# A change to a kernel

A Trainium2 kernel in raw Bass. Each change is traced through the code before it is run; then its result is given, and at the end why.

## The inputs

From the reference program:

~~~python
kernel_name = 'mk_xattn_seq_d2_seqx_r4_08a0d3'
~~~

The reference program's inputs, by name, type and shape:

~~~text
x: float32 [16, 512, 256]
ctx_768: float32 [16, 64, 192]
L0_xattn_Wqkv: float32 [256, 768]
L0_xattn_Wproj_sa: float32 [256, 256]
L0_xattn_bproj_sa: float32 [256]
L0_xattn_g1: float32 [256]
L0_xattn_b1: float32 [256]
L0_xattn_Wq_ca: float32 [256, 256]
L0_xattn_Wkv_ca: float32 [192, 512]
L0_xattn_Wproj_ca: float32 [256, 256]
L0_xattn_bproj_ca: float32 [256]
L0_xattn_g2: float32 [256]
L0_xattn_b2: float32 [256]
L0_xattn_Wff1: float32 [256, 1024]
L0_xattn_bff1: float32 [1024]
L0_xattn_Wff2: float32 [1024, 256]
L0_xattn_bff2: float32 [256]
L0_xattn_g3: float32 [256]
L0_xattn_b3: float32 [256]
L1_xattn_W_proj: float32 [192, 256]
L1_xattn_b_proj: float32 [256]
L1_xattn_g_state: float32 [256]
L1_xattn_beta_state: float32 [256]
L1_xattn_g_input: float32 [256]
L1_xattn_beta_input: float32 [256]
L1_xattn_g_out: float32 [256]
L1_xattn_beta_out: float32 [256]
L1_xattn_W_u: float32 [512, 256]
L1_xattn_b_u: float32 [256]
L1_xattn_W_r: float32 [512, 256]
L1_xattn_b_r: float32 [256]
L1_xattn_W_n: float32 [512, 256]
L1_xattn_b_n: float32 [256]
~~~

## The kernel

This version passes the check below. Parts that the changes do not touch are left out, as marked.

~~~python
import concourse.bass as bass
from concourse import mybir
from contextlib import ExitStack
def build(nc, x, ctx_768, l0_wqkv, l0_wproj_sa, l0_bproj_sa, l0_g1, l0_b1, l0_wq_ca, l0_wkv_ca, l0_wproj_ca,
          l0_bproj_ca, l0_g2, l0_b2, l0_wff1, l0_bff1, l0_wff2, l0_bff2, l0_g3, l0_b3, l1_w_proj, l1_b_proj,
          l1_g_state, l1_beta_state, l1_g_input, l1_beta_input, l1_g_out, l1_beta_out, l1_w_u, l1_b_u, l1_w_r,
          l1_b_r, l1_w_n, l1_b_n, out):
    f32 = mybir.dt.float32
    f32r = mybir.dt.float32r
    bf16 = mybir.dt.bfloat16
    ALU = mybir.AluOpType
    ACT = mybir.ActivationFunctionType
    AX = mybir.AxisListType
    B, T, D = x.shape
    C, DC = ctx_768.shape[1:]
    DFF = l0_wff1.shape[1]
    P = 128
    H = 16
    DH = D // H
    NT = T // P
    NF = D // P
    NFF = DFF // P
# ... lines 23 to 26 left out
    NP = H // 2
    QW = 32
    EPS = 1e-5
    ATT_SCALE = float(DH) ** -0.5
    ROUTE_SCALE = float(D) ** -0.5
    MASKED = -1e30
    SA_K = 3 * DH
    SA_KM = SA_K + 2
    CA_K = 6 * DH
    CA_KM = CA_K + 4
    es = ExitStack()
    with es:
        def sb(name, shape, dt=f32):
            return es.enter_context(nc.sbuf_tensor(name, shape, dt))
# ... lines 41 to 46 left out
        wff2 = sb("wff2", [P, NFF, D])
        wtok = sb("wtok", [P, NC, D])
        w_u = sb("w_u", [P, 2 * NF, D])
        w_r = sb("w_r", [P, 2 * NF, D])
        w_n = sb("w_n", [P, 2 * NF, D])
# ... lines 52 to 56 left out
        bff1 = sb("bff1", [P, NFF])
# ... lines 58 to 62 left out
        def col(name, f):
            return cols[:, COLS.index(name), f:f + 1]
# ... lines 65 to 67 left out
        maskT_bf = sb("maskT_bf", [P, P], bf16)
        neg_half = sb("neg_half", [P, NT])
        mark = sb("mark", [P, 1])
# ... lines 71 to 80 stand in the diff
        psnT = sb("psnT", [P, NF, T])
        parts = sb("parts", [P, 2, NF, T], f32r)
        part_hi, part_lo = parts[:, 0, :, :], parts[:, 1, :, :]
# ... lines 84 to 86 left out
        q2_st = sb("q2_st", [P, NP, T], f32r)
# ... lines 88 to 92 left out
        gT = sb("gT", [P, NFF, T])
# ... lines 94 to 105 left out
        rmax = sb("rmax", [P, 2 * NT])
        rden = sb("rden", [P, 2 * NT])
        route = sb("route", [P, NT, C])
        routeT = sb("routeT", [P, 2, P])
        gates = sb("gates", [P, 4, NF, T])
        xT, t_r, t_u, cand = (gates[:, k, :, :] for k in range(4))
        probs2 = gates[:, :, :, :].rearrange("p k f t -> p (k f) t")
        routed = cand.rearrange("p a (b d) -> p (a b) d", d=D)
        y_sb = t_r.rearrange("p a (b d) -> p (a b) d", d=D)
        d_q = nc.dram_tensor("d_q", [2, D, T], f32, kind="Internal").ap()
        d_k = nc.dram_tensor("d_k", [2, D, T], f32, kind="Internal").ap()
        d_q2 = nc.dram_tensor("d_q2", [2, D, T], f32, kind="Internal").ap()
        d_k2 = nc.dram_tensor("d_k2", [2, D, C], f32, kind="Internal").ap()
        bank = [es.enter_context(nc.psum_tensor(f"bank{k}", [P, 512], f32)) for k in range(3)]
        acc = [es.enter_context(nc.psum_tensor("acc0", [P, 512], f32))]
        wide = [es.enter_context(nc.psum_tensor(f"wide{k}", [P, 2, 512], f32)) for k in range(2)]
        MAX_UNITS = []
        for qb in range(NT):
            per = T // ((qb + 1) * P)
            MAX_UNITS += [(qb, h, per) for h in range(0, H, 2 * per)]
        ST_UNITS = [(g, kb, pr) for g in range(NG) for kb in range(NT) for pr in range(2)]
        def steps_of(text):
            words = [w.split(".") for w in text.split()]
            return [(w[0][0], w[0][1:], int(w[1]) if len(w) > 1 else 0) for w in words]
        NS = NG * NT
        NMAX = len(MAX_UNITS)
        def attend(lo, hi):
            steps = []
            for st in range(lo, hi):
                steps += [("A", "st", st)] if st < NS else []
                steps += [("A", "pv", st - 1)] if st else []
                if st and st % NT == 0:
                    steps += [("A", "norm", st // NT - 1)]
            return steps
# ... lines 140 to 185 stand in the diff
            ("q_hi_done", NF), ("k_hi_done", NF), ("q_lo_done", NF), ("k_lo_done", NF),
            ("q_hi_out", 16 * NF), ("q_lo_out", 16 * NF), ("k_hi_out", 16 * NF), ("k_lo_out", 16 * NF),
            ("q2_hi_out", 16 * NF), ("q2_lo_out", 16 * NF), ("k2_hi_out", 16), ("k2_lo_out", 16),
# ... lines 189 to 195 left out
            ("q2_hi_done", NF), ("q2_lo_done", NF),
            ("max2_done", NT), ("nm2_hi_done", 1), ("nm2_lo_done", 1), ("nmT2_done", 1), ("max2_stacked", 64),
            ("exp2_done", NP // 2), ("pv2_turned", NG), ("sum2_inv", NG), ("pv2_divided", NG), ("att2_done", NG), ("x2_done", 2),
# ... lines 199 to 211 stand in the diff
            "k": [(("k", f), ("k_lo_done", f + 1)) for f in range(NF)],
            "v": [(("v", i), ("v_done", i + 1)) for i in range(2)],
            "negm": [(("negmT", 0), ("nmT_done", 1))],
            "ctxT": [(("ctxT", 0), ("ctxT_done", 1))],
            "k2": [(("k2", 0), ("k2_lo_done", 1))],
# ... lines 217 to 220 left out
            "q2": [(("q2", f), ("q2_lo_done", f + 1)) for f in range(NF)],
# ... lines 222 to 224 left out
            "route": [(("route", 0), ("rexp_done", NT))],
            "psnT": [(("psnT", f), ("psn_done", f + 1)) for f in range(NF)],
            "routeT": [(("routeT", 0), ("routeT_done", 1))],
            "routed": [(("routed", i), ("routed_done", 2 * i + 2)) for i in range(2)],
            "innT": [(("innT", f), ("inn_done", f + 1)) for f in range(NF)],
            "new": [(("new", i), ("fin_norm", 2 * i + 2)) for i in range(2)],
        }
        for g in range(NG):
            BANK_OF["pv2", g] = [(("pv2", g), ("pv2_turned", g + 1))]
# ... lines 234 to 247 stand in the diff
        WIDE_OF.update({("max2", t): [(("max2", t), ("max2_done", t + 1))] for t in range(NT)})
        WIDE_OF.update({("st2", u): [(("st2", u), ("exp2_done", u + 1))] for u in range(NP // 2)})
        BY_STEPS = {("pv", g): ("pv_used", NT * (g + 1)) for g in range(NG)}
        PLACE = {}
        LAST = {}
        FILLS = {}
        for ring, tiles, of in (("bank", bank, BANK_OF), ("acc", acc, ACC_OF), ("wide", wide, WIDE_OF)):
            for phase, (_, steps) in PHASES.items():
                k = 0
                for stage, name, i in steps:
                    for use, reader in of.get((name, i), of.get(name, []) if i == 0 else []):
                        before = LAST.get((phase, ring, k))
                        fills = FILLS.get((phase, ring, k), 0) + (use not in BY_STEPS)
                        PLACE[phase, use] = (ring, k, before, fills)
                        FILLS[phase, ring, k] = fills
                        LAST[phase, ring, k] = (stage, *reader)
                        k = (k + 1) % len(tiles)
            for k in range(len(tiles)):
                sem(f"{ring}_full{k}", FILLS["loop", ring, k])
        TILES = {"bank": bank, "acc": acc, "wide": wide}
        class Now:
            def __init__(self):
                self.phase, self.j = "fill0", 0
            def batch(self, stage):
                return self.j, min(PHASES[self.phase][0] + AHEAD[stage], B)
        def free(pe, now, b, use):
            ring, k, before, _ = PLACE[now.phase, use]
            if before is not None:
                stage, name, c = before
                pe.wait_ge(S[name], n(name, now.batch(stage), c))
            else:
                names = []
                for phase in BEFORE[now.phase]:
                    while (phase, ring, k) not in LAST and BEFORE[phase]:
                        phase = BEFORE[phase][0]
# ... lines 283 to 288 stand in the diff
            ring, k, _, _ = PLACE[now.phase, use]
            return S[BY_STEPS[use][0]] if use in BY_STEPS else S[f"{ring}_full{k}"]
        def full(eng, now, use):
            ring, k, _, fills = PLACE[now.phase, use]
            if use in BY_STEPS:
                name, c = BY_STEPS[use]
                eng.wait_ge(S[name], n(name, now.batch("A"), c))
            else:
                j = PHASES[now.phase][0]
# ... lines 298 to 304 stand in the diff
        def run(eng, now, steps):
# ... lines 306 to 312 stand in the diff
                                steps[name](now.batch(stage), i)
                    now.j = 0
                else:
                    for stage, name, i in order:
                        if name in steps:
                            steps[name](now.batch(stage), i)
# ... lines 319 to 329 left out
        def _(sp):
# ... lines 331 to 334 left out
            with nc.allow_non_contiguous_dma(reason="vectors over features, once"):
                for i, v in enumerate(cols_dram):
# ... lines 337 to 341 left out
            for dst, w in ((wqkv, l0_wqkv), (wq_ca, l0_wq_ca), (wff1, l0_wff1), (wff2, l0_wff2), (w_u, l1_w_u),
                           (w_r, l1_w_r), (w_n, l1_w_n)):
# ... lines 344 to 347 left out
            assert sum(loads) == N_LOAD
            sp.wait_ge(zeroed, N_ZERO)
            for dst, w, bias in ((wproj_sa, l0_wproj_sa, l0_bproj_sa), (wproj_ca, l0_wproj_ca, l0_bproj_ca)):
                wv = w.rearrange("(g j d) n -> j d g n", j=HG, d=DH)
                for j in range(HG):
                    sp.dma_start(dst[j * QW:j * QW + DH, :, :], wv[j]).then_inc(pads_in, 16)
                sp.dma_start(dst[DH:DH + 1, 0, :], bias.rearrange("(a n) -> a n", a=1)).then_inc(pads_in, 16)
            now = Now()
            def load_p(b, _):
                if now.phase != "fill0":
                    sp.wait_ge(S["h1"], n("h1", b, 0))
                sp.dma_start(x_ln[:, :, :], x_v[b[0] + b[1]]).then_inc(S["x_in"], 16)
            def load_a(b, _):
                if now.phase != "fill1":
                    sp.wait_ge(S["ctxT_done"], n("ctxT_done", b, 0))
                for half in range(2):
                    sp.dma_start(ctx_sb[half * C:half * C + C, :], ctx_768[b[0] + b[1]]).then_inc(S["ctx_in"], 16)
                if now.phase != "fill1":
                    sp.wait_ge(S["x1_done"], n("x1_done", b, 0))
                sp.dma_start(x_res[:, :, :], x_v[b[0] + b[1]]).then_inc(S["x_res_in"], 16)
            def parts_out(b, name, dram):
                for f in range(NF):
                    for p, part in enumerate(("hi", "lo")):
# ... lines 371 to 374 left out
            def stack(b, name, dram, slots, dst, base_odd):
                for p, part in enumerate(("hi", "lo")):
                    out_sem = f"{name}_{part}_out"
                    sp.wait_ge(S[out_sem], n(out_sem, b, 16 * NF))
                    src = dram[p].rearrange("(m e d) t -> e d m t", e=2, d=DH)
                    for slot, of in enumerate(slots):
                        if of == p:
                            for e in range(2):
                                row = e * base_odd + slot * DH
                                sp.dma_start(dst[row:row + DH, :, :].bitcast(f32), src[e])\
                                  .then_inc(S[f"{name}_stacked"], 16)
            def stack_a(b, _):
                stack(b, "q", d_q, (0, 0, 1), q_st, P // 2)
                stack(b, "k", d_k, (0, 1, 0), k_st, P // 2)
            def k2_out(b, _):
                for p, part in enumerate(("hi", "lo")):
# ... lines 391 to 398 stand in the diff
                    src = d_k2[p].rearrange("(m e d) c -> e d m c", e=2, d=DH)
                    for slot, of in enumerate((0, 1, 0)):
                        if of == p:
                            for e in range(2):
                                row = e * 3 * DH + slot * DH
                                for half in range(2):
                                    sp.dma_start(k2_st[row:row + DH, 4 * half:4 * half + 4, e * C:e * C + C].bitcast(f32),
                                                 src[e][:, 4 * half:4 * half + 4, :]).then_inc(S["k2_stacked"], 16)
# ... lines 407 to 412 left out
            run(sp, now, {
                "load_p": load_p, "load_a": load_a,
# ... lines 415 to 421 stand in the diff
        @block.gpsimd
        def _(pool):
# ... lines 424 to 427 left out
            pool.memset(neg_half[:, :], -0.5).then_inc(consts, 1)
            pool.wait_ge(zeroed, N_ZERO)
            pool.affine_select(out=ident[:, :], in_=ident[:, :], compare_op=ALU.not_equal, fill=1.0, base=0,
                               pattern=[[-1, P]], channel_multiplier=1).then_inc(consts, 1)
            pool.affine_select(out=ident_bf[:, :], in_=ident_bf[:, :], compare_op=ALU.not_equal, fill=1.0, base=0,
                               pattern=[[-1, P]], channel_multiplier=1).then_inc(consts, 1)
            pool.affine_select(out=mask_bf[:, :], in_=mask_bf[:, :], compare_op=ALU.is_ge, fill=MASKED, base=0,
                               pattern=[[-1, P]], channel_multiplier=1).then_inc(consts, 1)
            pool.affine_select(out=maskT_bf[:, :], in_=maskT_bf[:, :], compare_op=ALU.is_ge, fill=MASKED, base=0,
                               pattern=[[1, P]], channel_multiplier=-1).then_inc(consts, 1)
# ... lines 438 to 446 stand in the diff
                for t in range(NT):
                    last = pool.tensor_tensor(xs[:, t, :], xs[:, t, :], bff2_row[:, :], ALU.add)
                last.then_inc(S["x2b_done"], 1)
            def finish(b, _):
                pool.wait_ge(S["fin_norm"], n("fin_norm", b, NT))
                for t in range(NT):
                    last = pool.tensor_tensor(y_sb[:, t, :], y_sb[:, t, :], gout_row[:, :], ALU.mult)
                last.then_inc(S["gained"], 1)
                pool.wait_ge(S["gained"], n("gained", b, 1))
                for t in range(NT):
                    last = pool.tensor_tensor(y_sb[:, t, :], y_sb[:, t, :], bout_row[:, :], ALU.add)
                last.then_inc(S["y_done"], 1)
                pool.wait_ge(S["y_done"], n("y_done", b, 1))
# ... lines 460 to 466 stand in the diff
        def _(act):
            act.wait_ge(w_in, N_LOAD)
# ... lines 469 to 488 left out
            def values(b, _):
                for i in range(2):
                    ps = full(act, now, ("v", i))
                    for t in range(2):
                        last = act.activation(v_sa[:, 2 * i + t, :, 0:DH],
# ... lines 494 to 499 left out
            def keys2_high(b, _):
                ps = full(act, now, ("k2", 0))
                act.activation(k2_hi[:, :, :], ps[:, 0:NF * C].rearrange("p (f c) -> p f c", f=NF), ACT.Copy)\
                   .then_inc(S["k2_hi_done"], 1)
            def values2(b, _):
                ps = full(act, now, ("v2", 0))
                for e in range(2):
                    rows = slice(e * C, e * C + C)
                    act.activation(v_ca[rows, :, e * QW:e * QW + DH],
                                   ps[rows, 0:D].rearrange("p (t e d) -> p e t d", e=2, d=DH)[:, e], ACT.Copy)\
# ... lines 510 to 520 left out
            def exps(b, st):
                kb = st % NT
                for pr in range(2):
                    ps = full(act, now, ("st", 2 * st + pr))
                    if st >= 2:
                        act.wait_ge(S["pv_used"], n("pv_used", b, st - 1))
                    act.activation(probs[:, st % 2, 2 * pr:2 * pr + 2, kb * P:T], ps[:, :, 0:T - kb * P], ACT.Exp,
# ... lines 528 to 534 stand in the diff
            def gelu(b, f):
                ps = full(act, now, ("ff1", f))
                act.activation(gT[:, f, :], ps[:, :], ACT.Gelu, bias=bff1[:, f:f + 1]).then_inc(S["gelu_done"], 1)
# ... lines 538 to 541 left out
            def route_exps(b, _):
                ps = full(act, now, ("route", 0))
                act.wait_ge(S["rbias_done"], n("rbias_done", b, 1))
                for t in range(NT):
                    act.activation(route[:, t, :], ps[:, t * C:t * C + C], ACT.Exp, bias=rmax[:, NT + t:NT + t + 1],
                                   scale=ROUTE_SCALE).then_inc(S["rexp_done"], 1)
            def route_turned(b, _):
                ps = full(act, now, ("routeT", 0))
                act.activation(routeT[:, :, :], ps[:, 0:2 * P].rearrange("p (i c) -> p i c", i=2), ACT.Copy)\
                   .then_inc(S["routeT_done"], 1)
            def gate(i, use, dst, done):
                def step(b, f):
                    ps = full(act, now, (use, f))
                    act.activation(dst[:, f, :], ps[:, :], ACT.Tanh, scale=0.5, bias=half_bias[:, i, f:f + 1])\
                       .then_inc(S[done], 1)
                return step
            def candidate(b, f):
                ps = full(act, now, ("n", f))
                act.activation(cand[:, f, :], ps[:, :], ACT.Tanh, bias=col("b_n", f)).then_inc(S["cand_done"], 1)
            run(act, now, {
                "ln1T": turned("ln1T", hT_a, "h1", "g1", "b1"),
                "q": high("q", None), "k": high("k", "q"), "q2": high("q2", "k"),
                "v": values, "ctxT": ctx_turned, "k2": keys2_high, "v2": values2, "tokT": tokens_turned,
                "ln2T": turned("ln2T", hT, "h2", "g2", "b2"),
                "ln3T": turned("ln3T", hT, "h3", "g3", "b3"),
                "psnT": turned("psnT", psnT, "psn_done", "g_state", "beta_state"),
                "innT": turned("innT", hT, "inn_done", "g_input", "beta_input"),
# ... lines 569 to 575 stand in the diff
            dve.memset(k_st[:, :, :].bitcast(f32), 1.0).then_inc(consts_dve, 1)
            dve.memset(k2_st[:, :, :].bitcast(f32), 0.0).then_inc(consts_dve, 1)
            dve.wait_ge(consts_dve, 2)
# ... lines 579 to 583 left out
            dve.memset(v_sa[:, :, :, DH:DH + 1], 1.0).then_inc(consts_dve, 1)
            dve.memset(v_ca[0:C, :, DH:DH + 1], 1.0).then_inc(consts_dve, 1)
            dve.memset(v_ca[C:2 * C, :, QW + DH:QW + DH + 1], 1.0).then_inc(consts_dve, 1)
            dve.wait_ge(w_in, N_LOAD)
            dve.tensor_scalar(half_bias[:, 0, :], cols[:, COLS.index("b_r"), :], 0.5, None, ALU.mult)\
               .then_inc(consts_dve, 1)
# ... lines 590 to 602 stand in the diff
                    for t in range(NT):
                        if ln == "fin" and t % 2 == 0:
                            full(dve, now, ("new", t // 2))
                        dve.bn_stats(stats[:, t, :], src(t))
                    dve.drain()
                    for t in range(NT):
                        dve.bn_aggr(mv[:, t, :], stats[:, t, :]).then_inc(S[f"{ln}_var"], 1)
                    dve.wait_ge(S[f"{ln}_var"], n(f"{ln}_var", b, NT))
# ... lines 611 to 616 stand in the diff
                        dve.tensor_scalar(dst[:, t, :], src(t), mv[:, t, 0:1], rstd[:, t:t + 1], ALU.subtract, ALU.mult)\
                           .then_inc(S[f"{ln}_norm"], 1)
                return step
# ... lines 620 to 630 left out
            def keys2_low(b, _):
                ps = full(dve, now, ("k2", 0))
# ... lines 633 to 638 left out
            def maximum(b, u):
                qb, h, per = MAX_UNITS[u]
                w = (qb + 1) * P
                ps = full(dve, now, ("max", u))
                dve.tensor_reduce(negm[:, qb, h:h + 2 * per].rearrange("p (m e) -> p e m", e=2),
                                  ps[:, :, 0:per * w].rearrange("p a (h w) -> p a h w", w=w), AX.X, ALU.max,
# ... lines 645 to 660 left out
            def normalise(use, pvT, att, names):
                blocked, inverted, divided, done = names
                def step(b, g):
# ... lines 664 to 669 left out
                    dve.reciprocal(inv[:, :], blocks[:, :, DH]).then_inc(S[inverted], 1)
# ... lines 671 to 676 left out
            def residual(use, src, done, first=None):
                def step(b, i):
                    if i == 0 and first is not None:
                        first(b)
# ... lines 681 to 691 left out
            def route_max(b, _):
                ps = full(dve, now, ("route", 0))
                dve.tensor_reduce(rmax[:, 0:NT], ps[:, 0:NT * C].rearrange("p (t c) -> p t c", t=NT), AX.X, ALU.max,
                                  negate=True).then_inc(S["rmax_done"], 1)
                dve.wait_ge(S["rmax_done"], n("rmax_done", b, 1))
                dve.tensor_scalar(rmax[:, NT:2 * NT], rmax[:, 0:NT], ROUTE_SCALE, None, ALU.mult)\
                   .then_inc(S["rbias_done"], 1)
            def route_sum(b, _):
                dve.wait_ge(S["rexp_done"], n("rexp_done", b, NT))
                dve.tensor_reduce(rden[:, 0:NT], route[:, :, :], AX.X, ALU.add).then_inc(S["rtotal_done"], 1)
                dve.wait_ge(S["rtotal_done"], n("rtotal_done", b, 1))
                dve.reciprocal(rden[:, NT:2 * NT], rden[:, 0:NT]).then_inc(S["rden_done"], 1)
            def routed_norm(b, _):
                dve.wait_ge(S["rden_done"], n("rden_done", b, 1))
                for i in range(2):
                    ps = full(dve, now, ("routed", i))
                    for t in (i, i + 2):
                        dve.tensor_scalar(routed[:, t, :], ps[:, (t // 2) * D:(t // 2) * D + D],
                                          rden[:, NT + t:NT + t + 1], None, ALU.mult).then_inc(S["routed_done"], 1)
            def reset(b, f):
                dve.wait_ge(S["tr_done"], n("tr_done", b, f + 1))
                dve.scalar_tensor_tensor(out=t_r[:, f, :], in0=t_r[:, f, :], scalar=1.0, in1=psnT[:, f, :],
                                         op0=ALU.add, op1=ALU.mult).then_inc(S["rp_done"], 1)
            def update(b, f):
                dve.wait_ge(S["cand_done"], n("cand_done", b, f + 1))
                dve.tensor_tensor(cand[:, f, :], cand[:, f, :], xT[:, f, :], ALU.subtract)\
                   .then_inc(S["diff_done"], 1)
                dve.wait_ge(S["diff_done"], n("diff_done", b, f + 1))
                dve.scalar_tensor_tensor(out=t_u[:, f, :], in0=t_u[:, f, :], scalar=1.0, in1=cand[:, f, :],
                                         op0=ALU.add, op1=ALU.mult).then_inc(S["step_done"], 1)
                dve.wait_ge(S["step_done"], n("step_done", b, f + 1))
                dve.scalar_tensor_tensor(out=cand[:, f, :], in0=t_u[:, f, :], scalar=0.5, in1=xT[:, f, :],
                                         op0=ALU.mult, op1=ALU.add).then_inc(S["new_done"], 1)
            def of(tile):
                return lambda t: tile[:, t, :]
            run(dve, now, {
                "ln1_stat": stat("ln1", of(x_ln), ("x_in", 16)), "ln1_norm": norm("ln1", of(x_ln), x_ln),
                "ln2_stat": stat("ln2", of(xs), ("x1_done", 2)), "ln2_norm": norm("ln2", of(xs), xh),
                "ln3_stat": stat("ln3", of(xs), ("x2_done", 2)), "ln3_norm": norm("ln3", of(xs), xh),
                "psn_stat": stat("psn", of(xs), ("x3_done", NT)), "psn_norm": norm("psn", of(xs), xh),
                "inn_stat": stat("inn", of(routed), ("routed_done", NT)), "inn_norm": norm("inn", of(routed), xh),
                "fin_stat": stat("fin", new_state), "fin_norm": norm("fin", new_state, y_sb),
                "q": low("q", None), "k": low("k", "q_lo_out"), "q2": low("q2", "k_lo_out"),
                "k2": keys2_low, "tok": tokens, "max": maximum, "max2": maximum2,
                "negm": split_max(negm, "max_done", len(MAX_UNITS), "nm_hi_done", "nm_lo_done"),
                "negm2": split_max(negm2, "max2_done", NT, "nm2_hi_done", "nm2_lo_done"),
                "norm": normalise("pv", turned[:, 0, :], attT, ("pv_turned", "sum_inv", "pv_divided", "att_done")),
# ... lines 739 to 745 stand in the diff
            pe.wait_ge(w_in, N_LOAD)
            pe.wait_ge(consts, N_CONST)
# ... lines 748 to 750 left out
            def turn(use, src, ready):
                def step(b, _):
                    for f in range(NF):
                        ps = free(pe, now, b, (use, f))
# ... lines 755 to 758 left out
                        last.then_inc(filled(now, (use, f)), 1)
                return step
            def project_T(use, w, at, rhs, ready):
                def step(b, _):
                    for f in range(NF):
                        ps = free(pe, now, b, (use, f))
                        for kt in range(NF):
                            pe.wait_ge(S[ready], n(ready, b, kt + 1))
                            last = pe.matmul(ps[:, :], w[:, kt, at + f * P:at + f * P + P], rhs[:, kt, :],
                                             start=(kt == 0), stop=(kt == NF - 1))
                        last.then_inc(filled(now, (use, f)), 1)
                return step
            def values(b, _):
                for i in range(2):
                    ps = free(pe, now, b, ("v", i))
                    for t in (2 * i, 2 * i + 1):
                        for kt in range(NF):
                            last = pe.matmul(ps[:, (t % 2) * D:(t % 2) * D + D], hT_a[:, kt, t * P:t * P + P],
                                             wqkv[:, kt, 2 * D:3 * D], start=(kt == 0), stop=(kt == NF - 1))
                    last.then_inc(filled(now, ("v", i)), 1)
            def ctx_turn(b, _):
                ps = free(pe, now, b, ("ctxT", 0))
# ... lines 781 to 783 left out
                last.then_inc(filled(now, ("ctxT", 0)), 1)
            def ctx_features(use, w):
                def step(b, _):
                    ps = free(pe, now, b, (use, 0))
# ... lines 788 to 792 left out
                    last.then_inc(filled(now, (use, 0)), 1)
                return step
            def ctx_rows(use, w, at):
                def step(b, _):
                    ps = free(pe, now, b, (use, 0))
                    for c in range(NC):
                        last = pe.matmul(ps[:, 0:D], ctxT[0:CK[c], c, :], w[0:CK[c], c, at:at + D],
                                         start=(c == 0), stop=(c == NC - 1))
                    last.then_inc(filled(now, (use, 0)), 1)
                return step
            def scores(b, u):
                if u == 0:
                    pe.wait_ge(S["q_stacked"], n("q_stacked", b, PER["q_stacked"]))
                    pe.wait_ge(S["k_stacked"], n("k_stacked", b, PER["k_stacked"]))
                qb, h0, per = MAX_UNITS[u]
                w = (qb + 1) * P
                ps = free(pe, now, b, ("max", u))
                for i in range(2 * per):
                    e, m, at = i % 2, (h0 + i) // 2, (i // 2) * w
                    pe.matmul(ps[:, e, at:at + w], q_st[64 * e:64 * e + SA_K, m, qb * P:qb * P + P],
                              k_st[64 * e:64 * e + SA_K, m, 0:w], start=True, stop=False)
                    last = pe.matmul(ps[:, e, at + qb * P:at + w], ident_bf[:, :], mask_bf[:, :],
                                     start=False, stop=True)
                last.then_inc(filled(now, ("max", u)), 1)
            def scores2(b, t):
                if t == 0:
                    pe.wait_ge(S["q2_stacked"], n("q2_stacked", b, PER["q2_stacked"]))
                    pe.wait_ge(S["k2_stacked"], n("k2_stacked", b, PER["k2_stacked"]))
                ps = free(pe, now, b, ("max2", t))
                for m in range(NP):
                    at = (m % 4) * 2 * C
                    last = pe.matmul(ps[:, m // 4, at:at + 2 * C], q2_st[0:CA_K, m, t * P:t * P + P],
                                     k2_st[0:CA_K, m, :], start=True, stop=True)
                last.then_inc(filled(now, ("max2", t)), 1)
            def turn_max(use, ready):
                def step(b, _):
                    ps = free(pe, now, b, (use, 0))
# ... lines 830 to 833 left out
                    last.then_inc(filled(now, (use, 0)), 1)
                return step
            def scores_T(b, st):
# ... lines 837 to 839 left out
                for pr in range(2):
                    u = 2 * st + pr
                    ps = free(pe, now, b, ("st", u))
# ... lines 843 to 848 left out
                    last.then_inc(filled(now, ("st", u)), 1)
            def weigh(b, st):
# ... lines 851 to 853 left out
                ps = free(pe, now, b, ("pv", g)) if kb == 0 else acc[0]
# ... lines 855 to 859 left out
            def scores2_T(b, u):
                if u == 0:
                    pe.wait_ge(S["max2_stacked"], n("max2_stacked", b, 64))
                ps = free(pe, now, b, ("st2", u))
                for i in range(2):
                    last = pe.matmul(ps[:, i, :], k2_st[0:CA_KM, 2 * u + i, :], q2_st[0:CA_KM, 2 * u + i, :],
                                     start=True, stop=True)
                last.then_inc(filled(now, ("st2", u)), 1)
            def weigh2(b, g):
                if g == 0:
                    pe.wait_ge(S["v2_done"], n("v2_done", b, 2))
                ps = free(pe, now, b, ("pv2", g))
# ... lines 872 to 875 left out
                last.then_inc(filled(now, ("pv2", g)), 1)
            def project_out(use, w, src, done):
                def step(b, i):
                    ps = free(pe, now, b, (use, i))
# ... lines 880 to 885 left out
                    last.then_inc(filled(now, (use, i)), 1)
                return step
            def hidden(b, f):
                ps = free(pe, now, b, ("ff1", f))
                for kt in range(NF):
                    if f == 0:
                        pe.wait_ge(S["h3"], n("h3", b, kt + 1))
                    last = pe.matmul(ps[:, :], wff1[:, kt, f * P:f * P + P], hT[:, kt, :],
                                     start=(kt == 0), stop=(kt == NF - 1))
                last.then_inc(filled(now, ("ff1", f)), 1)
            def hidden_out(b, t):
                ps = free(pe, now, b, ("ff2", t))
                for f in range(NFF):
                    if t == 0:
                        pe.wait_ge(S["gelu_done"], n("gelu_done", b, f + 1))
                    last = pe.matmul(ps[:, 0:D], gT[:, f, t * P:t * P + P], wff2[:, f, :],
                                     start=(f == 0), stop=(f == NFF - 1))
                last.then_inc(filled(now, ("ff2", t)), 1)
            def route_scores(b, _):
                ps = free(pe, now, b, ("route", 0))
                pe.wait_ge(S["xT_done"], n("xT_done", b, NF))
                pe.wait_ge(S["tokT_done"], n("tokT_done", b, NF))
                for t in range(NT):
                    for kt in range(NF):
                        last = pe.matmul(ps[:, t * C:t * C + C], xT[:, kt, t * P:t * P + P], tokT[:, kt, :],
                                         start=(kt == 0), stop=(kt == NF - 1))
                last.then_inc(filled(now, ("route", 0)), 1)
            def route_turn(b, _):
                ps = free(pe, now, b, ("routeT", 0))
                pe.wait_ge(S["rexp_done"], n("rexp_done", b, NT))
                for i in range(2):
                    last = pe.transpose(ps[:, i * P:i * P + P],
                                        route[:, 2 * i:2 * i + 2, :].rearrange("p t c -> p (t c)"), ident[:, :])
                last.then_inc(filled(now, ("routeT", 0)), 1)
            def route_tokens(b, _):
                pe.wait_ge(S["routeT_done"], n("routeT_done", b, 1))
                pe.wait_ge(S["tok_done"], n("tok_done", b, 1))
                for i in range(2):
                    ps = free(pe, now, b, ("routed", i))
                    rows = slice(i * C, i * C + C)
                    for t in (i, i + 2):
# ... lines 927 to 942 stand in the diff
                    ps = free(pe, now, b, ("new", i))
                    if i == 0:
                        pe.wait_ge(S["new_done"], n("new_done", b, NF))
                    for t in (2 * i, 2 * i + 1):
                        for f in range(NF):
                            at = (t % 2) * D + f * P
                            last = pe.transpose(ps[:, at:at + P], cand[:, f, t * P:t * P + P], ident[:, :])
                    last.then_inc(filled(now, ("new", i)), 1)
            run(pe, now, {
                "ln1T": turn("ln1T", x_ln, "ln1_norm"), "ln2T": turn("ln2T", xh, "ln2_norm"),
                "ln3T": turn("ln3T", xh, "ln3_norm"), "psnT": turn("psnT", xh, "psn_norm"),
                "innT": turn("innT", xh, "inn_norm"), "xT": turn("xT", xs, "x3_done"),
                "q": project_T("q", wqkv, 0, hT_a, "h1"), "k": project_T("k", wqkv, D, hT_a, "h1"),
                "q2": project_T("q2", wq_ca, 0, hT, "h2"), "v": values, "ctxT": ctx_turn,
                "k2": ctx_features("k2", wkv_ca), "tokT": ctx_features("tokT", wtok),
                "v2": ctx_rows("v2", wkv_ca, D), "tok": ctx_rows("tok", wtok, 0),
                "max": scores, "max2": scores2, "negm": turn_max("negmT", "nm_lo_done"),
                "negm2": turn_max("negm2T", "nm2_lo_done"), "st": scores_T, "pv": weigh, "st2": scores2_T,
                "pv2": weigh2,
# ... lines 962 to 969 stand in the diff
    import numpy as _np
    import concourse.bacc as _bacc
# ... lines 972 to 984 left out
    for i, (shape, dtype) in enumerate(_OUTS):
# ... lines 986 to 990 left out
~~~

## The check

Each version is built for the chip and then run in the instruction-level simulator with its race detector on. The run must end, and the outputs must be finite and agree with the reference within bounds. A version can fail by a data race, a semaphore race, a deadlock, NaN or inf, wrong values, a read of memory that it has not written, or a refusal by the build. The simulator fills memory that was never written with NaN and refuses most reads of bytes that still belong to an earlier tile.

## Change 1, to the kernel above

~~~diff
--- before.py
+++ after.py
@@ -71,10 +71,11 @@
         x_ln = sb("x_ln", [P, NT, D])
         x_res = sb("x_res", [P, NT, D])
         xs = sb("xs", [P, NT, D])
-        stats = sb("stats", [P, NT, 6])
-        mv = sb("mv", [P, NT, 2])
-        ve = sb("ve", [P, NT])
-        rstd = sb("rstd", [P, NT])
+        NORMS = ("ln1", "ln2", "ln3", "psn", "inn", "fin")
+        stats_of = sb("stats", [P, len(NORMS), NT, 6])
+        mv_of = sb("mv", [P, len(NORMS), NT, 2])
+        ve_of = sb("ve", [P, len(NORMS), NT])
+        rstd_of = sb("rstd", [P, len(NORMS), NT])
         xh = sb("xh", [P, NT, D])
         hT_a = sb("hT_a", [P, NF, T])
         hT = sb("hT", [P, NF, T])
@@ -140,46 +141,48 @@
         def maxes(lo, hi):
             return [("P", "max", u) for u in range(lo, hi)]
         ORDER = (
-            steps_of("Pload_p BctxT Bk2 Bv2") + attend(0, 1) + steps_of("Bproj.0 Bproj.1 Bln2_stat")
-            + attend(1, 2) + steps_of("BtokT Btok Aload_a Bln2_norm") + attend(2, 3) + steps_of("Bln2T")
-            + attend(3, 4) + steps_of("Bq2 Bstack2") + attend(4, 8)
-            + steps_of("Bmax2.0") + attend(8, 9) + steps_of("Bmax2.1 Bmax2.2") + attend(9, 10)
-            + steps_of("Bmax2.3 Bnegm2") + attend(10, 12)
-            + steps_of("Bst2.0 Bst2.1") + attend(12, 13) + steps_of("Bpv2.0 Bst2.2 Bpv2.1 Bnorm2.0 Pln1_stat")
-            + attend(13, 14) + steps_of("Bst2.3 Bpv2.2 Bnorm2.1 Pln1_norm") + attend(14, 15)
-            + steps_of("Bpv2.3 Bnorm2.2") + attend(15, 16) + steps_of("Bnorm2.3 Pln1T Bproj2.0 Bproj2.1 Bln3_stat")
-            + attend(16, 17) + steps_of("Pq Bln3_norm Pk Bln3T Pstack Bff1.0 Pv"))
+            attend(0, 1) + steps_of("Fnew Pload_p Ffin_stat Bproj.0 Ffin_norm Bproj.1 Bln2_stat") + attend(1, 2)
+            + steps_of("BctxT Bk2 Bk2_stack") + attend(2, 3) + steps_of("Bv2 Bln2_norm BtokT Btok Bln2T")
+            + attend(3, 4) + steps_of("Bq2 Bstack2 Aload_a") + attend(4, 9)
+            + steps_of("Bmax2.0") + attend(9, 10) + steps_of("Bmax2.1 Bmax2.2") + attend(10, 11)
+            + steps_of("Bmax2.3 Bnegm2") + attend(11, 14)
+            + steps_of("Bst2.0 Bst2.1 Bpv2.0") + attend(14, 15) + steps_of("Bst2.2 Bpv2.1 Bnorm2.0 Pln1_stat")
+            + steps_of("Bst2.3 Bpv2.2 Bnorm2.1 Pln1_norm") + attend(15, 16)
+            + steps_of("Bpv2.3 Bnorm2.2 Bnorm2.3") + attend(16, 17) + steps_of("Pln1T Bproj2.0 Bproj2.1 Bln3_stat")
+            + steps_of("Pq Bln3_norm Pk Bln3T Pstack Bff1.0 Pv"))
+        at = 0
         for f in range(1, NFF):
-            ORDER += steps_of(f"Bff1.{f}") + (maxes(f - 5, f - 4) if f >= 5 else [])
-        at = NFF - 5
+            hi = at + (f >= 5)
+            ORDER += steps_of(f"Bff1.{f}") + maxes(at, hi)
+            at = hi
         for t in range(NT):
             ORDER += steps_of(f"Bff2.{t}") + maxes(at, at + 1)
             at += 1
-        for text in ("Bpsn_stat BxT", "Broute", "Bpsn_norm", "BpsnT BrouteT", "Brouted Binn_stat", "Binn_norm",
-                     "BinnT", "Br.0", "Br.1", "Bu.0", "Bu.1"):
-            hi = at + 1 + (text in ("Broute", "Brouted Binn_stat", "Binn_norm", "Bpsn_norm"))
+        for text, more in (("Bpsn_stat BxT", 2), ("Broute", 2), ("Bpsn_norm", 1), ("BpsnT", 1), ("BrouteT", 1),
+                           ("Brouted Bra.0 Binn_stat", 1), ("Bra.1 Binn_norm", 1), ("BinnT", 1), ("Brb.0", 1),
+                           ("Brb.1", 1), ("Bu.0", 1), ("Bu.1", 0)):
+            hi = min(at + more, NMAX)
             ORDER += steps_of(text) + maxes(at, hi)
             at = hi
-        assert at == NMAX
-        ORDER += steps_of("Pnegm Bn.0 Bn.1 Bnew Bfin_stat Bfin_norm")
-        AHEAD = {"P": 2, "A": 1, "B": 0}
-        PHASES = {"fill0": (-2, "P"), "fill1": (-1, "AP"), "loop": (0, "ABP"), "drain0": (B - 2, "AB"),
-                  "drain1": (B - 1, "B")}
+        ORDER += maxes(at, NMAX) + steps_of("Pnegm Bn.0 Bn.1")
+        AHEAD = {"P": 3, "A": 2, "B": 1, "F": 0}
+        PHASES = {"fill0": (-3, "P"), "fill1": (-2, "AP"), "fill2": (-1, "BAP"), "loop": (0, "FBAP"),
+                  "drain0": (B - 3, "FBA"), "drain1": (B - 2, "FB"), "drain2": (B - 1, "F")}
         PHASES = {name: (j, [x for x in ORDER if x[0] in stages]) for name, (j, stages) in PHASES.items()}
-        BEFORE = {"fill0": [], "fill1": ["fill0"], "loop": ["fill1", "loop"], "drain0": ["loop"],
-                  "drain1": ["drain0"]}
-        PER, BASE, S = {}, {}, {}
-        def sem(name, per, base=0):
-            PER[name], BASE[name] = per, base
+        BEFORE = {"fill0": [], "fill1": ["fill0"], "fill2": ["fill1"], "loop": ["fill2", "loop"],
+                  "drain0": ["loop"], "drain1": ["drain0"], "drain2": ["drain1"]}
+        PER, S = {}, {}
+        def sem(name, per):
+            PER[name] = per
             S[name] = es.enter_context(nc.semaphore(name))
         def n(name, b, c):
             j, off = b
-            assert off * PER[name] + BASE[name] + c > 0, "a wait for nothing"
-            return j * PER[name] + (off * PER[name] + BASE[name] + c)
-        for ln in ("ln1", "ln2", "ln3", "psn", "inn", "fin"):
+            assert off * PER[name] + c > 0, "a wait for nothing"
+            return j * PER[name] + (off * PER[name] + c)
+        for ln in NORMS:
             sem(f"{ln}_var", NT + 1)
             sem(f"{ln}_rstd", 1)
-            sem(f"{ln}_norm", NT, 1 if ln == "fin" else 0)
+            sem(f"{ln}_norm", NT)
         for name, per in [
             ("x_in", 16), ("x_res_in", 16), ("ctx_in", 32),
             ("h1", NF), ("h2", NF), ("h3", NF), ("psn_done", NF), ("inn_done", NF), ("xT_done", NF),
@@ -199,13 +202,12 @@
             ("x2b_done", 1), ("gelu_done", NFF), ("x3_done", NT),
             ("rmax_done", 1), ("rbias_done", 1), ("rexp_done", NT), ("rtotal_done", 1), ("rden_done", 1),
             ("routeT_done", 1), ("routed_done", NT), ("tr_done", NF), ("tu_done", NF), ("rp_done", NF),
-            ("diff_done", NF), ("step_done", NF), ("new_done", NF), ("gained", 1),
+            ("cand_done", NF), ("diff_done", NF), ("step_done", NF), ("new_done", NF), ("gained", 1),
             ("y_done", 1),
         ]:
             sem(name, per)
-        sem("cand_done", NF, 1)
         sem("y_stored", 16)
-        sem("y_left", 1, 1)
+        sem("y_left", 1)
         BANK_OF = {
             "ln1T": [(("ln1T", f), ("h1", f + 1)) for f in range(NF)],
             "q": [(("q", f), ("q_lo_done", f + 1)) for f in range(NF)],
@@ -234,14 +236,15 @@
         for i in range(2):
             BANK_OF["proj", i] = [(("proj", i), ("x1_done", i + 1))]
             BANK_OF["proj2", i] = [(("proj2", i), ("x2_done", i + 1))]
-            BANK_OF["r", i] = [(("r", i), ("tr_done", i + 1))]
             BANK_OF["u", i] = [(("u", i), ("tu_done", i + 1))]
             BANK_OF["n", i] = [(("n", i), ("cand_done", i + 1))]
         for f in range(NFF):
             BANK_OF["ff1", f] = [(("ff1", f), ("gelu_done", f + 1))]
         for t in range(NT):
             BANK_OF["ff2", t] = [(("ff2", t), ("x3_done", t + 1))]
+        BANK_OF["ra", 1] = [(("r", 1), ("tr_done", 2))]
         ACC_OF = {("pv", NT * g): [(("pv", g), ("pv_turned", g + 1))] for g in range(NG)}
+        ACC_OF["ra", 0] = [(("r", 0), ("tr_done", 1))]
         WIDE_OF = {("max", u): [(("max", u), ("max_done", u + 1))] for u in range(len(MAX_UNITS))}
         WIDE_OF.update({("st", st): [(("st", u), ("exp_done", u + 1)) for u in (2 * st, 2 * st + 1)]
                         for st in range(NS)})
@@ -283,6 +286,8 @@
                     stage, name, _ = LAST.get((phase, ring, k), (None, None, 0))
                     if name is not None and name not in names:
                         names.append(name)
+                        if now.phase != "loop" and now.batch(stage)[1] <= 0:
+                            continue
                         pe.wait_ge(S[name], n(name, now.batch(stage), 0))
             return TILES[ring][k]
         def filled(now, use):
@@ -298,7 +303,7 @@
                 ahead = sum(FILLS.get((phase, ring, k), 0) for phase, (at, _) in PHASES.items()
                             if at < j and phase != "loop")
                 name = f"{ring}_full{k}"
-                eng.wait_ge(S[name], n(name, (now.j, max(0, min(j, B - 2))), ahead + fills))
+                eng.wait_ge(S[name], n(name, (now.j, max(0, min(j, B - 3))), ahead + fills))
             return TILES[ring][k]
         def outs_batch(now, b, use):
             return (now.batch("P"), 0) if use == "q2" else (b, 1)
@@ -306,7 +311,7 @@
             for phase, (_, order) in PHASES.items():
                 now.phase = phase
                 if phase == "loop":
-                    with eng.Fori(0, B - 2) as j:
+                    with eng.Fori(0, B - 3) as j:
                         now.j = j
                         for stage, name, i in order:
                             if name in steps:
@@ -391,8 +396,7 @@
                     sp.wait_ge(S[f"k2_{part}_done"], n(f"k2_{part}_done", b, 1))
                     sp.dma_start(d_k2[p].rearrange("(f p) c -> p f c", p=P), (k2_hi, k2_lo)[p][:, :, :].bitcast(f32))\
                       .then_inc(S[f"k2_{part}_out"], 16)
-            def stack_b(b, _):
-                stack(b, "q2", d_q2, (0, 0, 1), q2_st, 3 * DH)
+            def stack_k2(b, _):
                 for p, part in enumerate(("hi", "lo")):
                     out_sem = f"k2_{part}_out"
                     sp.wait_ge(S[out_sem], n(out_sem, b, 16))
@@ -415,7 +419,8 @@
                 "q": lambda b, _: parts_out(b, "q", d_q),
                 "k": lambda b, _: parts_out(b, "k", d_k),
                 "q2": lambda b, _: parts_out(b, "q2", d_q2),
-                "stack": stack_a, "k2": k2_out, "stack2": stack_b,
+                "stack": stack_a, "k2": k2_out, "k2_stack": stack_k2,
+                "stack2": lambda b, _: stack(b, "q2", d_q2, (0, 0, 1), q2_st, 3 * DH),
                 "negm": lambda b, _: maxima(b, "nmT_done", "max_stacked", q_st, lambda p: p // 2 * 64 + SA_K + p % 2),
                 "negm2": lambda b, _: maxima(b, "nmT2_done", "max2_stacked", q2_st, lambda p: CA_K + p),
             })
@@ -438,9 +443,10 @@
             pool.wait_ge(consts, N_CONST)
             now = Now()
             def root(ln):
+                k = NORMS.index(ln)
                 def step(b, _):
                     pool.wait_ge(S[f"{ln}_var"], n(f"{ln}_var", b, NT + 1))
-                    pool.tensor_tensor(rstd[:, :], ve[:, :], neg_half[:, :], ALU.pow).then_inc(S[f"{ln}_rstd"], 1)
+                    pool.tensor_tensor(rstd_of[:, k, :], ve_of[:, k, :], neg_half[:, :], ALU.pow).then_inc(S[f"{ln}_rstd"], 1)
                 return step
             def hidden_bias(b, _):
                 pool.wait_ge(S["ln3_norm"], n("ln3_norm", b, NT))
@@ -460,7 +466,7 @@
                 pool.dma_start(out_v[b[0] + b[1]], y_sb[:, :, :]).then_inc(S["y_stored"], 16)
                 pool.wait_ge(S["y_stored"], n("y_stored", b, 16))
                 pool.tensor_tensor(mark[:, :], neg_half[:, 0:1], neg_half[:, 0:1], ALU.mult).then_inc(S["y_left"], 1)
-            run(pool, now, {**{f"{ln}_stat": root(ln) for ln in ("ln1", "ln2", "ln3", "psn", "inn", "fin")},
+            run(pool, now, {**{f"{ln}_stat": root(ln) for ln in NORMS},
                             "ln3_norm": hidden_bias, "fin_norm": finish})
             pool.wait_ge(S["y_stored"], n("y_stored", (0, B), 0))
         @block.scalar
@@ -528,7 +534,7 @@
                                    scale=ATT_SCALE).then_inc(S["exp_done"], 1)
             def exps2(b, u):
                 ps = full(act, now, ("st2", u))
-                if u == 0:
+                if u == 0 and now.phase != "fill2":
                     act.wait_ge(S["y_left"], n("y_left", b, 0))
                 act.activation(probs2[:, 2 * u:2 * u + 2, :], ps[:, :, :], ACT.Exp,
                                scale=ATT_SCALE).then_inc(S["exp2_done"], 1)
@@ -569,7 +575,7 @@
                 "negm": maxima("negmT", "nmT_done"), "negm2": maxima("negm2T", "nmT2_done"),
                 "st": exps, "st2": exps2,
                 "ff1": gelu, "xT": state_turned, "route": route_exps, "routeT": route_turned,
-                "r": gate(0, "r", t_r, "tr_done"), "u": gate(1, "u", t_u, "tu_done"), "n": candidate,
+                "rb": gate(0, "r", t_r, "tr_done"), "u": gate(1, "u", t_u, "tu_done"), "n": candidate,
             })
         @block.vector
         def _(dve):
@@ -590,13 +596,13 @@
             dve.tensor_scalar(half_bias[:, 1, :], cols[:, COLS.index("b_u"), :], 0.5, None, ALU.mult)\
                .then_inc(consts_dve, 1)
             dve.tensor_scalar(w_n[:, 0:NF, :], w_n[:, 0:NF, :], 0.5, None, ALU.mult).then_inc(consts_dve, 1)
-            for i, name in enumerate(("fin_norm", "cand_done", "y_left")):
-                dve.memset(rmax[0:1, i:i + 1], 0.0).then_inc(S[name], 1)
             now = Now()
             def new_state(t):
                 _, k, _, _ = PLACE[now.phase, ("new", t // 2)]
                 return bank[k][:, (t % 2) * D:(t % 2) * D + D]
             def stat(ln, src, ready=None):
+                k = NORMS.index(ln)
+                stats, mv, ve = stats_of[:, k], mv_of[:, k], ve_of[:, k]
                 def step(b, _):
                     if ready is not None:
                         dve.wait_ge(S[ready[0]], n(ready[0], b, ready[1]))
@@ -611,6 +617,8 @@
                     dve.tensor_scalar(ve[:, :], mv[:, :, 1], EPS, None, ALU.add).then_inc(S[f"{ln}_var"], 1)
                 return step
             def norm(ln, src, dst):
+                k = NORMS.index(ln)
+                mv, rstd = mv_of[:, k], rstd_of[:, k]
                 def step(b, _):
                     dve.wait_ge(S[f"{ln}_rstd"], n(f"{ln}_rstd", b, 1))
                     for t in range(NT):
@@ -739,7 +747,7 @@
                 "norm2": normalise("pv2", turned[:, 1, :], att2T, ("pv2_turned", "sum2_inv", "pv2_divided", "att2_done")),
                 "proj": residual("proj", x_res, "x1_done", first_residual),
                 "proj2": residual("proj2", xs, "x2_done"), "ff2": hidden_residual,
-                "route": route_max, "routeT": route_sum, "routed": routed_norm, "r": reset, "n": update,
+                "route": route_max, "routeT": route_sum, "routed": routed_norm, "rb": reset, "n": update,
             })
         @block.tensor
         def _(pe):
@@ -927,16 +935,19 @@
                         last = pe.matmul(ps[:, (t // 2) * D:(t // 2) * D + D], routeT[rows, t // 2, :], tok[rows, :],
                                          start=True, stop=True)
                     last.then_inc(filled(now, ("routed", i)), 1)
-            def gate(use, w, first, first_ready):
+            def gate(use, w, first, first_ready, kts, half=False):
                 def step(b, f):
-                    ps = free(pe, now, b, (use, f))
-                    for kt in (2, 3, 0, 1):
+                    starts, ends = kts[0] in (0, 2) and not (half and kts[0] == 2), not half or kts[0] == 2
+                    ps = free(pe, now, b, (use, f)) if starts else TILES[PLACE[now.phase, (use, f)][0]][
+                        PLACE[now.phase, (use, f)][1]]
+                    for kt in kts:
                         rhs, ready, c = ((first, first_ready, kt + 1) if kt < NF else (hT, "inn_done", kt - NF + 1))
                         if f == 0:
                             pe.wait_ge(S[ready], n(ready, b, c))
                         last = pe.matmul(ps[:, :], w[:, kt, f * P:f * P + P], rhs[:, kt % NF, :],
-                                         start=(kt == 2), stop=(kt == 1))
-                    last.then_inc(filled(now, (use, f)), 1)
+                                         start=(starts and kt == kts[0]), stop=(ends and kt == kts[-1]))
+                    if ends:
+                        last.then_inc(filled(now, (use, f)), 1)
                 return step
             def new_turn(b, _):
                 for i in range(2):
@@ -962,8 +973,10 @@
                 "proj": project_out("proj", wproj_sa, attT, "att_done"),
                 "proj2": project_out("proj2", wproj_ca, att2T, "att2_done"),
                 "ff1": hidden, "ff2": hidden_out, "route": route_scores, "routeT": route_turn,
-                "routed": route_tokens, "r": gate("r", w_r, psnT, "psn_done"), "u": gate("u", w_u, psnT, "psn_done"),
-                "n": gate("n", w_n, t_r, "rp_done"), "new": new_turn,
+                "routed": route_tokens, "ra": gate("r", w_r, psnT, "psn_done", (0, 1), True),
+                "rb": gate("r", w_r, psnT, "psn_done", (2, 3), True),
+                "u": gate("u", w_u, psnT, "psn_done", (0, 1, 2, 3)),
+                "n": gate("n", w_n, t_r, "rp_done", (2, 3, 0, 1)), "new": new_turn,
             })
 _OUTS = [((16, 512, 256), 'float32')]
 def kernel(**inputs):
~~~

### Trace

1. Hunks in diff order.
- `stats`, `mv`, `ve`, `rstd` gain a dimension of six norms.
- ORDER is rebuilt. The last three steps of a batch (`new`, `fin_stat`, `fin_norm`) become a stage F in the following trip, `r` splits into `ra`/`rb`, `k2_stack` appears, and `load_a` and the maxima move.
- AHEAD, PHASES and BEFORE grow to four stages and seven phases. BASE is removed from `n`.
- `cand_done` and `y_left` lose their base increments.
- `r` places: `("r",1)` stays in `bank` under step `ra`; `("r",0)` moves to `acc`.
- `free` may skip a wait in a fill. `full` uses B-3, and `Fori` runs 0 to B-3.
- SP: k2 stacking is separated from q2 stacking.
- Pool: per-norm `root`.
- ACT: `exps2` skips `y_left` in fill2, and `r` is renamed `rb`.
- DVE: three priming memsets are dropped, stat/norm use slices, `rb` runs reset.
- PE: `gate` takes `kts` and `half`.

2. Batch numbers, B=16. fill0 (-3) gives P batch 0. fill1 gives A 0, P 1. fill2 gives B 0, A 1, P 2. Loop j=0..12 gives F j, B j+1, A j+2, P j+3. At j=12 these are 12, 13, 14, 15. drain0 has F 13, B 14, A 15; drain1 F 14, B 15; drain2 F 15. Every stage covers 0..15 once. Handovers P to A, A to B and B to F are each one trip apart.

3. `full` counts. In the loop the value is now.j*PER plus the fills of fill0, fill1 and fill2, plus the position. In drain0 `min(j, B - 3)` is 13, and 13 trips have run. drain1 adds drain0's fills because 13 < 14. In a fill, max(0, ...) is 0. The counts agree.

4. Can the assert in `n` fire now that the bases are gone? F in the loop has offset 0, so a call with c=0 would assert. Printed F waits use c of NF, NT, NT+1, 1, 2, 4 or 16. `free` passes c=0 only for the last user of a tile. The loop's last bank users are `negm`, `n.0`, `n.1`, which take all three banks, in stages P and B. The last acc user is `ra.0` (B). The wide users are never F. `exps2` passes c=0 with B at (j,1), which is positive, and fill2 skips it. No printed call asserts. Omitted B waits previously faced offset 0 in the loop, so their offsets did not get smaller.

5. Do first uses wait for the right readers? In loop trip 0 a bank last read under `cand_done` waits for (j+1)*2 = 2, meaning B 0 in fill2. Under `nmT_done` it waits for 3, meaning P 0..2. Trip 12 asks `cand_done` for 26, meaning B 0..12, complete after trip 11. In drain2 the two `new` tiles wait on names of drain1, whose B batch is capped at 16: all done. No wait exceeds the available increments.

6. Banks for F. In the loop `new` takes banks 0 and 1, `proj.0` bank 2, `proj.1` bank 0 again. `proj.1` waits `fin_norm` at 4j+2, and bank 1's next user `ctxT` waits 4j+4. DVE order is fin_stat, proj.0, fin_norm, proj.1; PE order is new, proj.0, proj.1. Is there a cycle? fin_norm needs `fin_rstd` from Pool, whose order puts fin_stat before fin_norm and ln2_stat. Pool then stalls on its store, which depends on nothing later. There is no cycle.

7. The gates buffer. F reads cand through `new`, and fin_norm writes y_sb over t_r in the following trip. Between `n` and fin_norm lie st.0, load_p, proj.0: none writes gates. DVE has waited `cand_done` for the n matmuls that read t_r, before writing y_sb. The next overwriter is `exps2`, on all of gates. It waits `n("y_left", b, 0)`, that is j+1, so F 0..j are stored. drain0 waits 14 and F 13 runs there earlier; drain1 waits 15. In fill2 no output yet occupies the buffer. `y_left` now has Pool as its only incrementer.

8. The `r` split. `ra` has kts (0,1): starts true, ends false. `rb` has kts (2,3): starts false, ends true, stop at kt=3, and only it increments. `u` and `n` both start and end. `ra.0` waits psn_done 1, 2; `rb.0` waits inn_done 1, 2. Could another group clear the open bits? The Trainium skill's PSUM page says `first_mm` clears only the bank it writes. `r0` is in acc0, and every pv step ends (attend(16,17)) before it. `r1` is in a bank k; the two innT tiles take k+1 and k+2. `u.0` returns to k and waits tr_done 2, and `rb.1` is issued earlier. The open groups survive.

9. acc0 reuse. `("r",0)` waits `pv_turned` 4 of the A batch, so DVE has read group 3. In drain1, without A, it waits tr_done of drain0: 15*2 = 30. Next trip's `("pv",0)` waits tr_done (j+1)*2, so ACT has read both. At fill2 `pv.0` waits pv_turned 4 from fill1. `acc_full0` now has PER 1; `("r",0)` is not in BY_STEPS, so fills is 1. The count agrees with PE's single increment per batch. `full("r",0)` uses the key that `ra` placed.

10. k2 stacking early. SP writes k2_st right after k2_out. Might st2 of the previous batch still be reading? SP waited k2_hi_done, which follows the k2 matmuls, issued after the earlier st2 on PE. The Trainium skill's TensorE page states that matmuls start and complete in program order. PE still waits k2_stacked and q2_stacked before max2, and the number of DMA increments is unchanged.

11. Loads and parts. `load_a` waits x1_done 2(j+2), met by B j+1's proj in the same trip; ctxT_done is likewise met, both steps being earlier in ORDER. SP reaches load_a after stack2, which needs nothing from load_a of that trip. `outs_batch` gives q2 (j,3): k outs from j+3 batches, those completed by the previous trip; in fill2 the value is 2. q_st and k_st are rewritten only after attend(16,17), since q and k matmuls follow it on PE.

12. Maxima. Units are 2+4+8+8 = 22. The table capped by `min` and the closing `maxes(at, NMAX)` cover all of them in order, before `Pnegm`. The wide ring derives its slots from ORDER itself.

13. xh. psnT transposes precede the routed matmuls on PE, and inn_stat waits on routed, so inn_norm overwrites xh only after the psnT reads. The ln2_norm of the next batch follows DVE's wait on the earlier `n`, after innT. hT follows the same chain on ACT through `n`.

14. Norm slices. Each norm's stats, mv and ve are written by DVE under that k; `root` reads `ve_of[:, k, :]` and writes `rstd_of[:, k, :]`, which `norm` reads with the same k. Operands are SBUF, which Pool may touch. Growth is 5*160 = 800 bytes per partition. The total is not printed. The dropped memsets wrote `rmax[0:1, 0:3]`; route_max writes rmax before any printed read of it.

15. Weighing. Orders, counts and buffer handovers close on the printed lines. Omitted waits and the SBUF total are the residual doubt. The riskiest new access is `exps2` over gates while batch j's output may still leave y_sb, closed by `act.wait_ge(S["y_left"], n("y_left", b, 0))` with b at (j,1). Next is the r0 group in acc0, closed by the pv_turned and tr_done waits. The forecast is a pass.

Verdict before the run: it passes the check (chance of passing: 84 in 100).

### Result

The version passed the check.

## Why change 1 passed

A near version deadlocked:

~~~text
DeadlockException: Deadlock detected!
simulate(): machine quiescent with 41 timeline(s) still parked — deadlock:
  core 0 I-1004: parked on SemWait { wait: SyncWait { sync_type: semaphore, id: 200, ant_name: Some("wide_full0"), wait_mode: sem_ge_reg, wait_value: None, wait_reg: Some("Activation_tmp_1001") }, receive_overhead_ns: 8 }
  core 0 I-2127: parked on SemWait { wait: SyncWait { sync_type: semaphore, id: 196, ant_name: Some("bank_full0"), wait_mode: sem_ge_reg, wait_value: None, wait_reg: Some("DVE_tmp_2124") }, receive_overhead_ns: 7 }
[cut]
~~~

From that version to this one:

~~~diff
--- before.py
+++ after.py
@@ -142,5 +142,5 @@
             return [("P", "max", u) for u in range(lo, hi)]
         ORDER = (
-            attend(0, 1) + steps_of("Fnew Pload_p Bproj.0 Bproj.1 Ffin_stat Bln2_stat Ffin_norm") + attend(1, 2)
+            attend(0, 1) + steps_of("Fnew Pload_p Ffin_stat Bproj.0 Ffin_norm Bproj.1 Bln2_stat") + attend(1, 2)
             + steps_of("BctxT Bk2 Bk2_stack") + attend(2, 3) + steps_of("Bv2 Bln2_norm BtokT Btok Bln2T")
             + attend(3, 4) + steps_of("Bq2 Bstack2 Aload_a") + attend(4, 9)
~~~

The easiest place to break was the three-tile `bank` ring at the start of a loop trip. `new` takes banks 0 and 1, `proj.0` bank 2, and `proj.1` bank 0 again. The reader of `("new", 0)` is `("fin_norm", 2 * i + 2)`, so PE's `free` for `proj.1` waits until `fin_norm` reaches 4j+2. DVE supplies those increments, so it must reach `fin_norm` before it blocks on `proj.1`.

The line that keeps this right is `steps_of("Fnew Pload_p Ffin_stat Bproj.0 Ffin_norm Bproj.1 Bln2_stat")`. DVE does `fin_stat`, `proj.0`, `fin_norm`, then `proj.1`. Of the ring, its `proj.0` needs only bank 2, which PE fills before it waits to refill bank 0 for `proj.1`.

The near version had `Bproj.0 Bproj.1 Ffin_stat Bln2_stat Ffin_norm`. DVE waited for PE to fill bank 0 with `proj.1`, and PE waited for DVE's later `fin_norm`: a cycle, met in the first loop trip, since fill2 has no F. The message shows DVE I-2127 parked on `bank_full0`; in the near order `proj.1` is the first DVE step of a trip that reads bank 0. Activation I-1004, parked on `wide_full0`, is likely the victim: PE, stuck before `attend(1, 2)`, never issues that step's scores. The PE entry is not among the lines shown.

The rule is the code's own: each engine runs its steps in ORDER, and a tile is refilled only after its named reader.

On a chip. No chip run of this version is shown, and a pass in the simulator leaves that open.

The trace in hindsight. The forecast was right. Step 6 decided it: it placed `proj.1` on bank 0, put its wait at 4j+2, and checked the DVE order "fin_stat, proj.0, fin_norm, proj.1", the order that avoids the cycle the near version fell into. The recounts hold: 13 loop trips, 22 maxima units, 30 for `tr_done` in drain1, 800 bytes of growth. 

Step 15 ranked `exps2` over the gates as riskiest rather than this bank order, though step 6 had closed the bank order. The pass settles the SBUF total that step 14 could not form and, for the simulator, the omitted waits that step 15 left open. Steps 4, 6 and 13 rest partly on left-out lines: omitted waits, the residual code that reads `proj`, and the code of the transposing steps.

To carry over. When steps of one batch are moved among another batch's steps on a small ring of PSUM tiles, find which reader each refill waits for, and check that the reading engine reaches that read before it waits for the refill itself.
